# Order of the sync queue's expert-output stores and second-round slot loads in the routed FFN

A Trainium2 kernel in raw Bass, reviewed for correctness before it was run.

## The reference

~~~python
import numpy as np
import jax
import jax.numpy as jnp
def _softmax(x, axis=-1):
    return jax.nn.softmax(x, axis=axis)
def _gelu(x):
    return jax.nn.gelu(x, approximate=True)
def _silu(x):
    return jax.nn.silu(x)
def _sigmoid(x):
    return jax.nn.sigmoid(x)
def _layernorm(x, axis=-1, eps=1e-05):
    m = jnp.mean(x, axis=axis, keepdims=True)
    v = jnp.var(x, axis=axis, keepdims=True)
    return (x - m) / jnp.sqrt(v + eps)
def _scatter_add(tgt, idx, src, axis=0):
    return tgt.at[idx].add(src)
def _segment_sum(src, seg, n):
    return jax.ops.segment_sum(src, seg, n)
kernel_name = 'mk_audio_tower_d1_tok_aud1d512_r4_2ed2b3'
def setup_inputs(seed: int=0):
    np.random.seed(seed)
    _w = jnp.asarray
    def _rec_inputs():
        import jax
        import jax.numpy as jnp
        _rk = jax.random.key(seed)
        x = -0.00238186 + 1.00146 * jax.random.normal(jax.random.fold_in(_rk, 1), (64, 5000), jnp.float32)
        return x
    x = _rec_inputs()
    def _L0_tok_setup():
        import jax, jax.numpy as jnp
        import numpy as np
        B, E, G, P = (8, 16, 5000, 128)
        MASK_DENSITY = 0.1
        key = jax.random.key(seed)
        k_x, k_w, k_m = jax.random.split(key, 3)
        x = jax.random.normal(k_x, (B, G), dtype=jnp.float32)
        weight = jax.random.normal(k_w, (E, G, P), dtype=jnp.float32) * 0.01
        bias = jnp.zeros((E, P), dtype=jnp.float32)
        mask = (jax.random.uniform(k_m, (G, P)) < MASK_DENSITY).astype(jnp.float32)
        return {'x': x, 'weight': weight, 'bias': bias, 'mask': mask}
    _L0_tok_all = _L0_tok_setup()
    _L0_tok_in = {k: v for k, v in _L0_tok_all.items() if k in ('weight', 'bias', 'mask')}
    del _L0_tok_all
    def _L0_attn_setup():
        import jax, jax.numpy as jnp
        import numpy as np
        D_MODEL = 128
        N_HEADS = 8
        DH = D_MODEL // N_HEADS
        Q_PROJ = D_MODEL // 2
        KV_PROJ = 2 * D_MODEL // 3
        ROPE_DIM = D_MODEL // 8
        R = ROPE_DIM // N_HEADS
        THETA = 10000.0
        EPS = 1e-05
        B, S = (2, 512)
        def layernorm(x, g, b):
            m = jnp.mean(x, axis=-1, keepdims=True)
            v = jnp.var(x, axis=-1, keepdims=True)
            return (x - m) * jax.lax.rsqrt(v + EPS) * g + b
        def rope_cos_sin(seq_len, dtype):
            inv_freq = THETA ** (-jnp.arange(0, R, 2, dtype=jnp.float32) / R)
            ang = jnp.arange(seq_len, dtype=jnp.float32)[:, None] * inv_freq
            cos = jnp.concatenate([jnp.cos(ang), jnp.cos(ang)], axis=-1)
            sin = jnp.concatenate([jnp.sin(ang), jnp.sin(ang)], axis=-1)
            return (cos.astype(dtype), sin.astype(dtype))
        def apply_rope(x, cos, sin):
            x1, x2 = jnp.split(x, 2, axis=-1)
            rot = jnp.concatenate([-x2, x1], axis=-1)
            return x * cos + rot * sin
        def _reference_tuple_inner(x, W_dq, W_uq, W_qr, W_dkv, W_ukv, W_kr, W_o, q_ln_g, q_ln_b, kv_ln_g, kv_ln_b):
            b, s, d = x.shape
            cq = layernorm(x @ W_dq, q_ln_g, q_ln_b)
            Q = (cq @ W_uq).reshape(b, s, N_HEADS, DH).transpose(0, 2, 1, 3)
            Qr = (cq @ W_qr).reshape(b, s, N_HEADS, R).transpose(0, 2, 1, 3)
            cos, sin = rope_cos_sin(s, x.dtype)
            Qr = apply_rope(Qr, cos, sin)
            q = jnp.concatenate([Q, Qr], axis=-1)
            ckv = layernorm(x @ W_dkv, kv_ln_g, kv_ln_b)
            KV = ckv @ W_ukv
            K, V = (KV[..., :D_MODEL], KV[..., D_MODEL:])
            K = K.reshape(b, s, N_HEADS, DH).transpose(0, 2, 1, 3)
            Kr = (x @ W_kr).reshape(b, s, N_HEADS, R).transpose(0, 2, 1, 3)
            Kr = apply_rope(Kr, cos, sin)
            k = jnp.concatenate([K, Kr], axis=-1)
            v = V.reshape(b, s, N_HEADS, DH).transpose(0, 2, 1, 3)
            scale = 1.0 / jnp.sqrt(jnp.asarray(DH + R, x.dtype))
            scores = jnp.einsum('bhqd,bhkd->bhqk', q, k) * scale
            mask = jnp.tril(jnp.ones((s, s), dtype=bool))
            scores = jnp.where(mask, scores, jnp.finfo(scores.dtype).min)
            attn = jax.nn.softmax(scores, axis=-1)
            out = jnp.einsum('bhqk,bhkd->bhqd', attn, v)
            out = out.transpose(0, 2, 1, 3).reshape(b, s, d)
            return (out @ W_o.T, ckv)
        key = jax.random.key(seed)
        ks = jax.random.split(key, 9)
        p = lambda k, shape: 0.01 * jax.random.normal(k, shape, jnp.float32)
        return {'x': jax.random.normal(ks[0], (B, S, D_MODEL), jnp.float32), 'W_dq': p(ks[1], (D_MODEL, Q_PROJ)), 'W_uq': p(ks[2], (Q_PROJ, D_MODEL)), 'W_qr': p(ks[3], (Q_PROJ, ROPE_DIM)), 'W_dkv': p(ks[4], (D_MODEL, KV_PROJ)), 'W_ukv': p(ks[5], (KV_PROJ, 2 * D_MODEL)), 'W_kr': p(ks[6], (D_MODEL, ROPE_DIM)), 'W_o': p(ks[7], (D_MODEL, D_MODEL)), 'q_ln_g': jnp.ones((Q_PROJ,), jnp.float32), 'q_ln_b': jnp.zeros((Q_PROJ,), jnp.float32), 'kv_ln_g': jnp.ones((KV_PROJ,), jnp.float32), 'kv_ln_b': jnp.zeros((KV_PROJ,), jnp.float32)}
    _L0_attn_all = _L0_attn_setup()
    _L0_attn_in = {k: v for k, v in _L0_attn_all.items() if k in ('W_dq', 'W_uq', 'W_qr', 'W_dkv', 'W_ukv', 'W_kr', 'W_o', 'q_ln_g', 'q_ln_b', 'kv_ln_g', 'kv_ln_b')}
    del _L0_attn_all
    def _L0_ffn_setup():
        import jax, jax.numpy as jnp
        import numpy as np
        E = 64
        K = 2
        D = 128
        H = 64
        NSH = 2
        ROUTE_SCALE = 2.5
        CAP = 256
        STD = 0.02
        key = jax.random.key(seed)
        ks = jax.random.split(key, 8)
        x = jax.random.normal(ks[0], (4, 512, D), dtype=jnp.float32)
        gate_w = jax.random.normal(ks[1], (E, D), dtype=jnp.float32) * STD
        w1 = jax.random.normal(ks[2], (E, D, H), dtype=jnp.float32) * STD
        w3 = jax.random.normal(ks[3], (E, D, H), dtype=jnp.float32) * STD
        w2 = jax.random.normal(ks[4], (E, H, D), dtype=jnp.float32) * STD
        sw1 = jax.random.normal(ks[5], (D, H * NSH), dtype=jnp.float32) * STD
        sw3 = jax.random.normal(ks[6], (D, H * NSH), dtype=jnp.float32) * STD
        sw2 = jax.random.normal(ks[7], (H * NSH, D), dtype=jnp.float32) * STD
        return {'x': x, 'gate_w': gate_w, 'w1': w1, 'w3': w3, 'w2': w2, 'sw1': sw1, 'sw3': sw3, 'sw2': sw2}
    _L0_ffn_all = _L0_ffn_setup()
    _L0_ffn_in = {k: v for k, v in _L0_ffn_all.items() if k in ('gate_w', 'w1', 'w3', 'w2', 'sw1', 'sw3', 'sw2')}
    del _L0_ffn_all
    return {'x': x, 'L0_tok_weight': _L0_tok_in['weight'], 'L0_tok_bias': _L0_tok_in['bias'], 'L0_tok_mask': _L0_tok_in['mask'], 'L0_attn_W_dq': _L0_attn_in['W_dq'], 'L0_attn_W_uq': _L0_attn_in['W_uq'], 'L0_attn_W_qr': _L0_attn_in['W_qr'], 'L0_attn_W_dkv': _L0_attn_in['W_dkv'], 'L0_attn_W_ukv': _L0_attn_in['W_ukv'], 'L0_attn_W_kr': _L0_attn_in['W_kr'], 'L0_attn_W_o': _L0_attn_in['W_o'], 'L0_attn_q_ln_g': _L0_attn_in['q_ln_g'], 'L0_attn_q_ln_b': _L0_attn_in['q_ln_b'], 'L0_attn_kv_ln_g': _L0_attn_in['kv_ln_g'], 'L0_attn_kv_ln_b': _L0_attn_in['kv_ln_b'], 'L0_ffn_gate_w': _L0_ffn_in['gate_w'], 'L0_ffn_w1': _L0_ffn_in['w1'], 'L0_ffn_w3': _L0_ffn_in['w3'], 'L0_ffn_w2': _L0_ffn_in['w2'], 'L0_ffn_sw1': _L0_ffn_in['sw1'], 'L0_ffn_sw3': _L0_ffn_in['sw3'], 'L0_ffn_sw2': _L0_ffn_in['sw2']}
def reference(x, L0_tok_weight, L0_tok_bias, L0_tok_mask, L0_attn_W_dq, L0_attn_W_uq, L0_attn_W_qr, L0_attn_W_dkv, L0_attn_W_ukv, L0_attn_W_kr, L0_attn_W_o, L0_attn_q_ln_g, L0_attn_q_ln_b, L0_attn_kv_ln_g, L0_attn_kv_ln_b, L0_ffn_gate_w, L0_ffn_w1, L0_ffn_w3, L0_ffn_w2, L0_ffn_sw1, L0_ffn_sw3, L0_ffn_sw2):
    import jax
    import jax.numpy as jnp
    def _L0_tok_ref(x, weight, bias, mask):
        import jax, jax.numpy as jnp
        import numpy as np
        B, E, G, P = (8, 16, 5000, 128)
        MASK_DENSITY = 0.1
        W = weight * mask[None, :, :]
        out = jnp.einsum('bg,egp->bep', x, W)
        return out + bias[None, :, :]
    def _L0_attn_ref(x, W_dq, W_uq, W_qr, W_dkv, W_ukv, W_kr, W_o, q_ln_g, q_ln_b, kv_ln_g, kv_ln_b):
        import jax, jax.numpy as jnp
        import numpy as np
        D_MODEL = 128
        N_HEADS = 8
        DH = D_MODEL // N_HEADS
        Q_PROJ = D_MODEL // 2
        KV_PROJ = 2 * D_MODEL // 3
        ROPE_DIM = D_MODEL // 8
        R = ROPE_DIM // N_HEADS
        THETA = 10000.0
        EPS = 1e-05
        B, S = (2, 512)
        def layernorm(x, g, b):
            m = jnp.mean(x, axis=-1, keepdims=True)
            v = jnp.var(x, axis=-1, keepdims=True)
            return (x - m) * jax.lax.rsqrt(v + EPS) * g + b
        def rope_cos_sin(seq_len, dtype):
            inv_freq = THETA ** (-jnp.arange(0, R, 2, dtype=jnp.float32) / R)
            ang = jnp.arange(seq_len, dtype=jnp.float32)[:, None] * inv_freq
            cos = jnp.concatenate([jnp.cos(ang), jnp.cos(ang)], axis=-1)
            sin = jnp.concatenate([jnp.sin(ang), jnp.sin(ang)], axis=-1)
            return (cos.astype(dtype), sin.astype(dtype))
        def apply_rope(x, cos, sin):
            x1, x2 = jnp.split(x, 2, axis=-1)
            rot = jnp.concatenate([-x2, x1], axis=-1)
            return x * cos + rot * sin
        def _reference_tuple_inner(x, W_dq, W_uq, W_qr, W_dkv, W_ukv, W_kr, W_o, q_ln_g, q_ln_b, kv_ln_g, kv_ln_b):
            b, s, d = x.shape
            cq = layernorm(x @ W_dq, q_ln_g, q_ln_b)
            Q = (cq @ W_uq).reshape(b, s, N_HEADS, DH).transpose(0, 2, 1, 3)
            Qr = (cq @ W_qr).reshape(b, s, N_HEADS, R).transpose(0, 2, 1, 3)
            cos, sin = rope_cos_sin(s, x.dtype)
            Qr = apply_rope(Qr, cos, sin)
            q = jnp.concatenate([Q, Qr], axis=-1)
            ckv = layernorm(x @ W_dkv, kv_ln_g, kv_ln_b)
            KV = ckv @ W_ukv
            K, V = (KV[..., :D_MODEL], KV[..., D_MODEL:])
            K = K.reshape(b, s, N_HEADS, DH).transpose(0, 2, 1, 3)
            Kr = (x @ W_kr).reshape(b, s, N_HEADS, R).transpose(0, 2, 1, 3)
            Kr = apply_rope(Kr, cos, sin)
            k = jnp.concatenate([K, Kr], axis=-1)
            v = V.reshape(b, s, N_HEADS, DH).transpose(0, 2, 1, 3)
            scale = 1.0 / jnp.sqrt(jnp.asarray(DH + R, x.dtype))
            scores = jnp.einsum('bhqd,bhkd->bhqk', q, k) * scale
            mask = jnp.tril(jnp.ones((s, s), dtype=bool))
            scores = jnp.where(mask, scores, jnp.finfo(scores.dtype).min)
            attn = jax.nn.softmax(scores, axis=-1)
            out = jnp.einsum('bhqk,bhkd->bhqd', attn, v)
            out = out.transpose(0, 2, 1, 3).reshape(b, s, d)
            return (out @ W_o.T, ckv)
        return _reference_tuple_inner(x, W_dq, W_uq, W_qr, W_dkv, W_ukv, W_kr, W_o, q_ln_g, q_ln_b, kv_ln_g, kv_ln_b)[0]
    def _L0_ffn_ref(x, gate_w, w1, w3, w2, sw1, sw3, sw2):
        import jax, jax.numpy as jnp
        import numpy as np
        E = 64
        K = 2
        D = 128
        H = 64
        NSH = 2
        ROUTE_SCALE = 2.5
        CAP = 256
        STD = 0.02
        bs, slen, d = x.shape
        xf = x.reshape(-1, d)
        logits = xf @ gate_w.T
        scores = jax.nn.sigmoid(logits.astype(jnp.float32))
        top_scores, top_idx = jax.lax.top_k(scores, K)
        top_scores = top_scores / (top_scores.sum(-1, keepdims=True) + 1e-20)
        top_scores = top_scores * ROUTE_SCALE
        flat_e = top_idx.reshape(-1)
        x_pairs = jnp.repeat(xf, K, axis=0)
        oh = jax.nn.one_hot(flat_e, E, dtype=jnp.int32)
        pos = jnp.take_along_axis(jnp.cumsum(oh, axis=0), flat_e[:, None], axis=1)[:, 0] - 1
        buf = jnp.zeros((E, CAP, d), dtype=xf.dtype).at[flat_e, pos].set(x_pairs, mode='drop')
        h = jax.nn.silu(jnp.einsum('ecd,edh->ech', buf, w1)) * jnp.einsum('ecd,edh->ech', buf, w3)
        y = jnp.einsum('ech,ehd->ecd', h, w2)
        valid = (pos < CAP)[:, None]
        y_pairs = jnp.where(valid, y[flat_e, jnp.minimum(pos, CAP - 1)], 0.0)
        routed = (y_pairs.reshape(-1, K, d) * top_scores[..., None].astype(xf.dtype)).sum(axis=1)
        shared = jax.nn.silu(xf @ sw1) * (xf @ sw3) @ sw2
        return (shared + routed).reshape(bs, slen, d)
    h = _L0_tok_ref(x, L0_tok_weight, L0_tok_bias, L0_tok_mask)
    h = h + _L0_attn_ref(_layernorm(h, axis=-1), L0_attn_W_dq, L0_attn_W_uq, L0_attn_W_qr, L0_attn_W_dkv, L0_attn_W_ukv, L0_attn_W_kr, L0_attn_W_o, L0_attn_q_ln_g, L0_attn_q_ln_b, L0_attn_kv_ln_g, L0_attn_kv_ln_b)
    h = h + _L0_ffn_ref(_layernorm(h, axis=-1), L0_ffn_gate_w, L0_ffn_w1, L0_ffn_w3, L0_ffn_w2, L0_ffn_sw1, L0_ffn_sw3, L0_ffn_sw2)
    return h
_drawn_inputs = setup_inputs
def setup_inputs(seed=0):
    import zlib
    import numpy as np
    out = dict(_drawn_inputs(seed))
    spreads = {'L0_tok_bias': (0.0, 0.1),
     'L0_attn_q_ln_g': (1.0, 0.6),
     'L0_attn_q_ln_b': (0.0, 2.0),
     'L0_attn_kv_ln_g': (1.0, 0.6),
     'L0_attn_kv_ln_b': (0.0, 0.8)}
    factors = {'L0_attn_W_dq': 57.432,
     'L0_attn_W_uq': 200.0,
     'L0_attn_W_qr': 60.746,
     'L0_attn_W_kr': 61.065}
    for name, (base, spread) in spreads.items():
        noise = np.random.default_rng([zlib.crc32(name.encode()), seed]).standard_normal(out[name].shape)
        drawn = base * np.exp(spread * noise) if base else spread * noise
        out[name] = jnp.asarray(drawn.astype(out[name].dtype))
    for name, factor in factors.items():
        out[name] = (out[name] * factor).astype(out[name].dtype)
    return out
~~~

## The kernel before

This version deadlocked:

~~~text
DeadlockException: Deadlock detected!
simulate(): machine quiescent with 5 timeline(s) still parked — deadlock:
  core 0 I-187: parked on SemWait { wait: SyncWait { sync_type: semaphore, id: 197, ant_name: Some("y_copied"), wait_mode: sem_ge_imm, wait_value: Some(7), wait_reg: None }, receive_overhead_ns: 0 }
  core 0 I-2297: parked on SemWait { wait: SyncWait { sync_type: semaphore, id: 129, ant_name: Some("xs_in4"), wait_mode: sem_ge_imm, wait_value: Some(16), wait_reg: None }, receive_overhead_ns: 12 }
  core 0 I-3339: parked on SemWait { wait: SyncWait { sync_type: semaphore, id: 192, ant_name: Some("silu"), wait_mode: sem_ge_imm, wait_value: Some(9), wait_reg: None }, receive_overhead_ns: 11 }
  core 0 I-475: parked on SemWait { wait: SyncWait { sync_type: semaphore, id: 199, ant_name: Some("y_out_1"), wait_mode: sem_ge_imm, wait_value: Some(128), wait_reg: None }, receive_overhead_ns: 8 }
  core 0 I-870: parked on SemWait { wait: SyncWait { sync_type: semaphore, id: 189, ant_name: Some("xs_transposed"), wait_mode: sem_ge_imm, wait_value: Some(9), wait_reg: None }, receive_overhead_ns: 4 }
  Core 0: ACT waits for PE, PE waits for SP, SP waits for ACT.
  The program has branches, so an instruction said to be still to come may never run.
[cut]
~~~

Parts that the change does not touch are left out, as marked.

~~~python
import math
from contextlib import ExitStack
from itertools import islice
import numpy as np
import concourse.bass as bass
from concourse import mybir
ALU = mybir.AluOpType
ACT = mybir.ActivationFunctionType
AX = mybir.AxisListType
F32 = mybir.dt.float32
BF16 = mybir.dt.bfloat16
U32 = mybir.dt.uint32
I32 = mybir.dt.int32
P = 128
B, S, G, D = 64, 16, 5000, 128
NCH = 2 * B * (S // 2) // P
GC = G // P
GREM = G - GC * P
UC = GC // 3
UNITS = 6
RING = 2 * UNITS
NH, DH, R = 8, 16, 2
DK = DH + R
QP, KVP, RD = D // 2, 2 * D // 3, D // 8
E, H = 64, 64
SLOTS, SLOTS2 = 64, 32
NCH1 = 5
DIRECT = NCH - 2
ROWS = (E * SLOTS, E * SLOTS2)
PAIRS = E // 2
PG = 4
GROUPS1, GROUPS = ROWS[0] // (PG * P), sum(ROWS) // (PG * P)
ROUTE_SCALE = 2.5
CAP = 256
GATHERED_EARLY = 4
WREM = 16
LEAD = 3
SCATTERED = {4: (0,), 5: (1,), 6: (2, 3), 7: (4,)}
HELD = 4
POOL_SHARE = (3, 3)
VECTOR_SHARE = (2, 1, 1, 1, 1)
EPS = 1e-5
NEG = -3.0e38
SCALE = 1.0 / math.sqrt(DK)
FAR = 100000.0
C_ID, C_IOTA, C_COS, C_SIN, C_PAR, C_W = 0, 128, 192, 208, 224, 226
C_QKV = 2 * P
M_BEFORE, M_UPTO, M_SAME, M_W = 0, P, 2 * P, 3 * P
def EXPERTS(g):
    slots = SLOTS if g < GROUPS1 else SLOTS2
    count = PG * P // slots
    return (g if g < GROUPS1 else g - GROUPS1) * count, count, slots
def X_BANK(i):
    return (0, 3, 4, 6, 0)[i]
def T_BANK(g):
    return 2 if g < GROUPS1 else (0, 2)[g % 2]
def U_BANK(g):
    return 5 if g == 1 else 1 if g < GROUPS1 else (1, 5)[g % 2]
def M_BANK(g):
    return 4 if g < GROUPS1 else (3, 4)[g % 2]
def Y_BANK(g):
    return 7 if g < GROUPS1 else (7, 6)[g % 2]
def S_BANK(i):
    return ((1, 5, 7), (0, 2, 3))[i]
def A_BANK(j):
    return {NCH - 2: 0, NCH - 1: 5}.get(j, 6)
def MASK_BANK(t):
    return (5, 7, 2)[t]
def SPLIT(t):
    return HELD + (2, 2, 4)[t]
def QUARTER(t, n):
    edges = (0, HELD, SPLIT(t), 10, UC)
    return edges[n], edges[n + 1]
def MID_TILE(g):
    return 4 if g == GROUPS1 - 1 else g % 2 + (0 if g < GROUPS1 else 2)
def shape_constants():
    c = np.zeros((P, C_W), np.float32)
    c[:, C_ID:C_ID + P] = np.eye(P)
    c[:, C_IOTA:C_IOTA + E] = np.arange(E)
    c[:, C_COS:C_COS + S] = np.cos(np.arange(S))
    c[:, C_SIN:C_SIN + S] = np.sin(np.arange(S))
    c[:, C_PAR:C_PAR + 2] = np.arange(P)[:, None] // SLOTS == np.arange(2)[None]
    return c
def order_masks():
    half, batch = np.arange(P) // B, np.arange(P) % B
    m = np.zeros((P, M_W), np.float32)
    m[:, M_BEFORE:M_BEFORE + P] = batch[:, None] < batch[None, :]
    m[:, M_UPTO:M_UPTO + P] = batch[:, None] <= batch[None, :]
    m[:, M_SAME:M_SAME + P] = batch[:, None] * 2 + half[:, None] < batch[None, :] * 2 + half[None, :]
    return m
def tower_kernel(nc, x, tok_w, tok_b, tok_mask, W_dq, W_uq, W_qr, W_dkv, W_ukv, W_kr, W_o,
                 q_ln_g, q_ln_b, kv_ln_g, kv_ln_b, gate_w, w1, w3, w2, sw1, sw3, sw2, consts, masks, out):
    with ExitStack() as ctx:
        def sb(name, shape, dt=F32):
            return ctx.enter_context(nc.sbuf_tensor(name, shape, dt))
        def sem(name):
            return ctx.enter_context(nc.semaphore(name))
        xs_dram, ys_dram = ([nc.dram_tensor(f"expert_{name}_{r + 1}", (ROWS[r], D), F32, kind="Internal").ap()
                             for r in range(2)] for name in ("inputs", "outputs"))
        bank = [ctx.enter_context(nc.psum_tensor(f"bank{i}", [P, 512], F32)) for i in range(8)]
        ring = sb("ring", [P, RING * UC * D])
        mask = sb("mask", [P, GC * D])
        w13 = sb("w13", [P, E, 2, H])
        w2p = sb("w2p", [P, PAIRS, D])
        xT = sb("xT", [P, GC * B])
        xrem = sb("xrem", [P, B])
        cst = sb("cst", [P, C_W])
        ltri = sb("ltri", [P, P], BF16)
        ones = sb("ones", [P, P], BF16)
        wproj = sb("wproj", [P, QP + KVP])
        wuq = sb("wuq", [P, D])
        wukv = sb("wukv", [P, 2 * D])
        lnp = sb("lnp", [P, 4])
        woT = sb("woT", [P, D])
        gwT = sb("gwT", [P, E])
        rope_in = sb("rope_in", [P, 2, RD])
        wkr = sb("wkr", [P, S, R, NH])
        wqr = sb("wqr", [P, S, R, NH])
        half = sb("half", [P, 2])
        shift = sb("shift", [P, 2])
        offset = sb("offset", [P, 2])
        hres = sb("hres", [P, NCH, D])
        xf = sb("xf", [P, NCH, D])
        xfT = sb("xfT", [P, NCH * P])
        xnT = sb("xnT", [P, P])
        oT = sb("oT", [P, P])
        stats = sb("stats", [P, 4, 6])
        warm = sb("warm", [P, 1])
        mv = sb("mv", [P, 4, 2])
        rstd = sb("rstd", [P, 4])
        qkn = sb("qkn", [P, QP + KVP])
        cqT = sb("cqT", [P, P])
        ckvT = sb("ckvT", [P, P])
        kcat = sb("kcat", [P, S, NH, DK])
        vcat = sb("vcat", [P, D, S])
        qcat = sb("qcat", [P, NH, DK])
        prod = sb("prod", [P, S * NH * DK])
        sc = sb("sc", [P, S * NH])
        mx = sb("mx", [P, 3, NH])
        o = sb("o", [P, D])
        top = sb("top", [P, NCH, 8])
        topi = sb("topi", [P, NCH, 8], U32)
        ew = sb("ew", [P, 3, NCH, 2])
        wts = sb("wts", [P, NCH, 2])
        msel = sb("msel", [P, NCH, E], BF16)
        flag = sb("flag", [P, 2])
        flag_i = sb("flag_i", [P, 1], I32)
        rank = sb("rank", [P, 2])
        slot = sb("slot", [P, NCH, 2])
        s_idx = sb("scatter_index", [P, NCH, 2], U32)
        g_idx = sb("gather_index", [P, NCH, 2], U32)
        wrem = w2p[0:GREM + 1, 0:S, :]
        def ring_view(a, n):
            return ring[:, a:a + n]
        xs = ring_view(0, sum(ROWS) * D // P).rearrange("p (i d) -> p i d", d=D)
        ys = ring_view(6144, sum(ROWS) * D // P).rearrange("p (i d) -> p i d", d=D)
        yg = ring_view(12288, 2 * NCH * D).rearrange("p (i d) -> p i d", d=D)
        xsT = [ring_view(14336 + 512 * i, 512) for i in range(2)]
        hT = [ring_view(15360 + 512 * i, 512) for i in range(2)]
        sil = [ring_view(16384 + 256 * i, 256).rearrange("p (i h) -> p i h", h=H) for i in range(2)]
        sw13 = ring_view(16896, 2 * D).rearrange("p (a d) -> p a d", a=2)
        sw2s = ring_view(17152, D)
        fin = ring_view(17280, NCH * D).rearrange("p (j d) -> p j d", d=D)
        ssil, shs = ring_view(18304, 512), ring_view(18816, 512)
        hm = [mask[:, a:a + 512].rearrange("p (i d) -> p i d", d=D) for a in (0, 512, 1024, 1536, 4096)]
        gt = [mask[:, 3072 + 512 * i:3584 + 512 * i].rearrange("p (i h) -> p i h", h=2 * H) for i in range(2)]
        xst = w13[0:B].rearrange("p e a h -> p (e a h)")[:, 0:G]
        zeros = w13[:].rearrange("p e a h -> p (e a h)")[:, 6144:8192]
        wo, gw, mrem = hres[:, NCH - 1, :], hres[:, NCH - 2, :], hres[:, NCH - 3, :]
        xn = qkn[:, 0:D]
        rjunk = prod[:, 0:2 * E].rearrange("p (k e) -> p k e", k=2)
        m_in = ring_view(0, M_W)
        m_bf = ring_view(512, M_W // 2).bitcast(BF16)
        sel_bf = ring_view(1024, NCH * E // 2).bitcast(BF16).rearrange("p (j e) -> p j e", e=E)
        pick = ring_view(1536, E)
        gates = ring_view(2048, NCH * E).rearrange("p (j e) -> p j e", e=E)
        f_sil = ring_view(3072, 2 * H).rearrange("p (a h) -> p a h", h=H)
        f_mid = ring_view(3328, 2 * H)
        f_midT = ring_view(3584, P)
        def far(j):
            return bank[A_BANK(j)][:, 2 * P:2 * P + 2]
        def raw(j):
            return bank[A_BANK(j)][:, 0:(2 * j + 2) * NH]
        def o_raw(j):
            return bank[A_BANK(j)][:, P:P + D]
        more = [bank[1][:, 0:2 * D], bank[1][:, 2 * D:4 * D], bank[4][:]]
        query = bank[3][:, C_QKV:C_QKV + D].rearrange("p (h d) -> p h d", d=DH)
        query_rope = bank[3][:, C_QKV + D:C_QKV + D + RD].rearrange("p (r h) -> p h r", r=R)
        ident = cst[:, C_ID:C_ID + P]
        iota = cst[:, C_IOTA:C_IOTA + E]
        s_x, s_cst, s_rem, s_mrem = sem("x_in"), sem("cst_in"), sem("rem_in"), sem("mrem_in")
        s_pw, s_qw, s_tw, s_sw = sem("proj_w_in"), sem("qkv_w_in"), sem("turned_w_in"), sem("shared_w_in")
        s_mask = [sem(f"mask_in{t}") for t in range(3)]
        s_ring = [sem(f"ring_in{i}") for i in range(RING)]
        s_w13, s_w2 = sem("w13_in"), sem("w2_in")
        s_xs = [sem(f"xs_in{i}") for i in range(GROUPS // 2)]
        s_ones, s_onesx, s_ltri, s_zsrc, s_zero = (sem("ones_set"), sem("ones_row_set"), sem("ltri_set"),
                                                   sem("zero_source"), [sem("slots_zeroed_1"), sem("slots_zeroed_2")])
        s_xTp, s_xTs, s_wTp, s_wT, s_rope = (sem("x_transposed"), sem("xT_copied"), sem("w_transposed"),
                                             sem("wT_copied"), sem("rope_turned"))
        s_masked, s_pmask, s_remm, s_tok = sem("piece_masked"), sem("unit_masked_pool"), sem("rem_masked"), sem("third_summed")
        s_held = sem("mask_held")
        s_hres = sem("h_kept")
        s_var_h, s_var_qk, s_var_h2 = sem("variance_h"), sem("variance_qk"), sem("variance_h2")
        s_rstd_h, s_rstd_qk, s_rstd_h2 = sem("rstd_h"), sem("rstd_qk"), sem("rstd_h2")
        s_off = sem("norm_offset")
        s_xn, s_xnT, s_xnTs, s_proj = sem("xn"), sem("xn_transposed"), sem("xnT_copied"), sem("projected")
        s_qkn, s_qkT, s_qkTs, s_qkv, s_kv = (sem("qk_normed"), sem("qk_transposed"), sem("qkT_copied"), sem("qkv"),
                                             sem("qkv_copied"))
        s_prod, s_v = sem("keys_times_query"), sem("values")
        s_sc, s_p, s_o, s_oT, s_oTs, s_att = (sem("scores"), sem("probs"), sem("heads"), sem("o_transposed"),
                                              sem("oT_copied"), sem("attended"))
        s_xf, s_xfT, s_xfTs, s_gate = sem("xf"), sem("xf_transposed"), sem("xfT_copied"), sem("gate_logits")
        s_sel, s_rank, s_slot, s_scat = (sem("selected"), sem("ranked"), sem("slots"),
                                                  [sem("scattered_1"), sem("scattered_2")])
        s_top, s_exp, s_gidx = sem("top2"), sem("top2_exp"), sem("gather_slots")
        s_sh1, s_ssil, s_shs, s_sh2, s_shared = (sem("shared_up"), sem("shared_silu"), sem("shared_mid"),
                                                 sem("shared_down"), sem("shared_added"))
        s_t1, s_xsT, s_m1, s_sil, s_hm, s_t2, s_hT, s_m2, s_ys = (
            sem("xs_transposed"), sem("xsT_copied"), sem("up"), sem("silu"), sem("mid"), sem("mid_transposed"),
            sem("midT_copied"), sem("down"), sem("y_copied"))
        s_hmz = sem("mid_zeroed")
        s_yout = [sem("y_out_1"), sem("y_out_2")]
        s_yg = [sem(f"y_gathered{j}") for j in range(NCH)]
        s_fin, s_out = sem("final"), sem("out")
        s_total, s_flag = sem("expert_totals"), sem("flag")
        s_fm, s_fsel, s_fpos, s_fgate = sem("order_masks_in"), sem("full_selected"), sem("full_positions"), sem("full_gates")
        s_f1, s_fsil, s_fmid, s_ft, s_fT, s_f2, s_facc = (sem("full_up"), sem("full_silu"), sem("full_mid"),
            sem("full_transposed"), sem("full_midT"), sem("full_down"), sem("full_added"))
        s_fg = sem("full_product")
        s_dve, s_pool = sem("vector_chain"), sem("gpsimd_chain")
        tw = tok_w[:, 0:GC * P, :].rearrange("e (p c) n -> e p (c n)", c=GC)
        tm = tok_mask[0:GC * P, :].rearrange("(p c) n -> p (c n)", c=GC)
        def both(j, t, a, b):
            r = (j % 2) * UNITS + 2 * t
            return ring[:, r * UC * D:(r + 2) * UC * D].rearrange("p (u f) -> p u f", u=2)[:, :, a * D:b * D]
        def unit(j, q, a=0, b=UC):
            r = (j % 2) * UNITS + q
            return ring[:, (r * UC + a) * D:(r * UC + b) * D]
        block = ctx.enter_context(nc.Block())
        @block.sync
        def _(sp):
            for j in range(NCH):
                for q in range(UNITS):
                    t, par = q // 2, q % 2
                    if j == 0 and par == 0:
                        sp.dma_start(mask[:, t * UC * D:(t + 1) * UC * D],
                                     tm[:, t * UC * D:(t + 1) * UC * D]).then_inc(s_mask[t], 16)
                    if j >= 2:
                        sp.wait_ge(s_tok, 3 * (j - 2) + t + 1)
                    sp.dma_start(unit(j, q), tw[2 * j + par, :, t * UC * D:(t + 1) * UC * D]).then_inc(
                        s_ring[(j % 2) * UNITS + q], 16)
                    if j == 0 and q == 0:
                        sp.dma_start(xst, x).then_inc(s_x, 16)
                    if j == 0 and q == UNITS - 1:
                        sp.dma_start(wrem[0:GREM], tok_w[:, GC * P:G, :].rearrange("e g n -> g e n")).then_inc(s_rem, 16)
                        sp.dma_start(wrem[GREM:GREM + 1], tok_b.rearrange("(a e) n -> a e n", a=1)).then_inc(s_rem, 16)
                        sp.dma_start(mrem[0:GREM, :], tok_mask[GC * P:G, :]).then_inc(s_mrem, 16)
                    if j == 1 and q == UNITS - 1:
                        sp.dma_start(wproj[:, 0:QP], W_dq).then_inc(s_pw, 16)
                        sp.dma_start(wproj[:, QP:QP + KVP], W_dkv).then_inc(s_pw, 16)
                        sp.dma_start(rope_in[:, 0, :], W_kr).then_inc(s_pw, 16)
                        sp.dma_start(rope_in[0:QP, 1, :], W_qr).then_inc(s_pw, 16)
                        sp.dma_start(wuq[0:QP, :], W_uq).then_inc(s_qw, 16)
                        sp.dma_start(wukv[0:KVP, :], W_ukv).then_inc(s_qw, 16)
                        for i, (v, n) in enumerate(((q_ln_g, QP), (q_ln_b, QP), (kv_ln_g, KVP), (kv_ln_b, KVP))):
                            sp.dma_start(lnp[0:n, i:i + 1], v.rearrange("(n a) -> n a", a=1)).then_inc(s_qw, 16)
                        sp.dma_start(wo, W_o).then_inc(s_tw, 16)
                        sp.dma_start(gw[0:E, :], gate_w).then_inc(s_tw, 16)
            sp.wait_ge(s_xTp, 5)
            sp.wait_ge(s_zero[0], 32)
            sp.wait_ge(s_zero[1], 16)
            sp.dma_start(w13[:, :, 0, :], w1.rearrange("e d h -> d e h")).then_inc(s_w13, 16)
            sp.dma_start(w13[:, :, 1, :], w3.rearrange("e d h -> d e h")).then_inc(s_w13, 16)
            def load_w2(par, rows, pairs):
                a, b = rows
                sp.dma_start(w2p[64 * par + a:64 * par + b, pairs[0]:pairs[1]],
                             w2[par + 2 * pairs[0]:2 * pairs[1]:2, a:b].rearrange("i h d -> h i d")).then_inc(s_w2, 16)
            load_w2(1, (0, H), (0, PAIRS))
            load_w2(0, (WREM, H), (0, PAIRS))
            load_w2(0, (0, WREM), (S, PAIRS))
            def load_slots(r, i):
                t = 8 * i - (PG * GROUPS1 if r else 0)
                sp.dma_start(xs[:, 8 * i:8 * i + 8, :],
                             xs_dram[r][P * t:P * (t + 8), :].rearrange("(i p) d -> p i d", p=P)).then_inc(s_xs[i], 16)
            def store_group(g):
                r, t = (0, PG * g) if g < GROUPS1 else (1, PG * (g - GROUPS1))
                sp.wait_ge(s_ys, g + 1)
                sp.dma_start(ys_dram[r][P * t:P * (t + PG), :].rearrange("(i p) d -> p i d", p=P),
                             ys[:, PG * g:PG * g + PG, :]).then_inc(s_yout[r], 16)
            sp.wait_ge(s_tok, 3 * (NCH - 1))
            sp.wait_ge(s_scat[0], 16 * 2 * NCH1)
            for i in range(GROUPS1 // 2):
                load_slots(0, i)
            sp.wait_ge(s_tok, 3 * NCH)
            load_w2(0, (0, WREM), (0, S))
            sp.dma_start(sw13[:, 0, :], sw1).then_inc(s_sw, 16)
            sp.dma_start(sw13[:, 1, :], sw3).then_inc(s_sw, 16)
            sp.dma_start(sw2s, sw2).then_inc(s_sw, 16)
            for g in range(GROUPS1):
                store_group(g)
            sp.wait_ge(s_scat[1], 16 * 2 * (NCH - NCH1))
            for i in range(GROUPS1 // 2, GROUPS // 2):
                load_slots(1, i)
            for g in range(GROUPS1, GROUPS):
                store_group(g)
            def write_out():
                for i in range(NCH // 2):
                    sp.wait_ge(s_fin, 2 * i + 2)
                    for par in range(2):
                        sp.dma_start(out[:, 4 * i + par:4 * i + 4:2, :],
                                     fin[64 * par:64 * par + 64, 2 * i:2 * i + 2, :]).then_inc(s_out, 16)
            write_out()
            sp.wait_ge(s_out, 16 * NCH)
            full = sp.value_load(flag_i[0:1, 0:1], min_val=0, max_val=1)
            with sp.If(full == 1):
                sp.wait_ge(s_yout[0], 16 * GROUPS1)
                sp.dma_start(m_in, masks).then_inc(s_fm, 16)
                sp.wait_ge(s_facc, 1 + NCH * PAIRS)
                for par in range(2):
                    sp.dma_start(out[:, par::2, :], fin[64 * par:64 * par + 64]).then_inc(s_out, 16)
                sp.wait_ge(s_out, 16 * (NCH + 2))
        @block.gpsimd
        def _(pool):
            pool.memset(half[:], -0.5).then_inc(s_pool, 1)
            pool.memset(zeros, 0.0).then_inc(s_zsrc, 1)
            pool.wait_ge(s_ones, 1)
            pool.affine_select(out=ltri[:], in_=ones[:], pattern=[[1, P]], compare_op=ALU.is_ge, fill=0.0,
                               base=-1, channel_multiplier=-1).then_inc(s_ltri, 1)
            pool.wait_ge(s_pool, 1)
            def root(s_var, n, a, b, s_rstd):
                pool.wait_ge(s_var, n)
                pool.tensor_tensor(rstd[:, a:b], mv[:, a:b, 1], half[:, 0:b - a], ALU.pow).then_inc(s_rstd, 1)
            pieces = iter([(j, q) for j in range(NCH) for q in range(UNITS)])
            def mask_pieces(n):
                for j, q in islice(pieces, n):
                    pool.wait_ge(s_ring[(j % 2) * UNITS + q], 16 * (j // 2 + 1))
                    if j == 0:
                        pool.wait_ge(s_mask[q // 2], 16)
                    m = (q // 2) * UC
                    pool.tensor_tensor(unit(j, q, SPLIT(q // 2), UC), unit(j, q, SPLIT(q // 2), UC), mask[:, (m + SPLIT(q // 2)) * D:(m + UC) * D],
                                       ALU.mult).then_inc(s_pmask, 1)
            def root_h(j):
                root(s_var_h, j + 1, 0, 1, s_rstd_h)
            def root_qk(j):
                root(s_var_qk, j + 1, 1, 3, s_rstd_qk)
            def root_h2(j):
                root(s_var_h2, j + 1, 3, 4, s_rstd_h2)
            def scatter(j):
                if j == 0:
                    pool.wait_ge(s_zero[0], 32)
                if j == NCH1:
                    pool.wait_ge(s_zero[1], 16)
                pool.wait_ge(s_slot, j + 1)
                for k in range(2):
                    pool.indirect_dma_start(
                        out=xs_dram[j // NCH1], out_offset=bass.IndirectOffsetOnAxis(ap=s_idx[:, j, k:k + 1], axis=0),
                        in_=xf[:, j, :], in_offset=None, bounds_check=ROWS[j // NCH1] - 1, oob_is_err=False).then_inc(s_scat[j // NCH1], 16)
            for c in range(NCH):
                b, d = c - 2, c - 3
                mask_pieces(POOL_SHARE[0])
                if d >= 0:
                    root_h2(d)
                if b >= 0:
                    root_qk(b)
                mask_pieces(POOL_SHARE[1])
                if c >= 1:
                    root_h(c - 1)
                for j in SCATTERED.get(c, ()):
                    scatter(j)
            def mid(g):
                pool.wait_ge(s_sil, g + 1)
                if g >= 2:
                    pool.wait_ge(s_t2, g - 1)
                pool.tensor_tensor(hm[g % 2].rearrange("p i (a h) -> p i a h", a=2),
                                   sil[g % 2].rearrange("p i (a h) -> p i a h", a=1).to_broadcast([P, PG, 2, H]),
                                   gt[g % 2].rearrange("p i (a h) -> p i a h", a=2), ALU.mult).then_inc(s_hm, 1)
            pool.wait_ge(s_held, 4)
            pool.wait_ge(s_masked, 6)
            pool.wait_ge(s_pmask, UNITS * NCH)
            for i in (4, 2, 3):
                pool.memset(hm[i], 0.0).then_inc(s_hmz, 1)
            root_qk(NCH - 2)
            root_h(NCH - 1)
            root_qk(NCH - 1)
            root_h2(NCH - 3)
            mid(0)
            mid(1)
            mid(2)
            root_h2(NCH - 2)
            mid(3)
            scatter(NCH - 3)
            root_h2(NCH - 1)
            mid(4)
            scatter(NCH - 2)
            mid(5)
            scatter(NCH - 1)
            mid(6)
            def gather(j):
                r = j // NCH1
                for k in range(2):
                    pool.indirect_dma_start(
                        out=yg[:, 2 * j + k, :], out_offset=None, in_=ys_dram[r],
                        in_offset=bass.IndirectOffsetOnAxis(ap=g_idx[:, j, k:k + 1], axis=0),
                        bounds_check=ROWS[r] - 1, oob_is_err=False).then_inc(s_yg[j], 16)
            pool.wait_ge(s_gidx, 2)
            pool.wait_ge(s_yout[0], 16 * GROUPS1)
            for j in range(GATHERED_EARLY):
                gather(j)
            pool.wait_ge(s_ys, GROUPS)
            for j in range(GATHERED_EARLY, NCH1):
                gather(j)
            pool.wait_ge(s_yout[1], 16 * (GROUPS - GROUPS1))
            for j in range(NCH1, NCH):
                gather(j)
        @block.scalar
        def _(act):
            act.dma_start(cst[:], consts).then_inc(s_cst, 16)
            def hold_mask(t):
                act.wait_ge(s_mask[t], 16)
                act.copy(bank[MASK_BANK(t)][:], mask[:, t * UC * D:(t * UC + HELD) * D]).then_inc(s_held, 1)
            hold_mask(0)
            hold_mask(1)
            for i in range(5):
                act.wait_ge(s_xTp, i + 1)
                w = min(8, GC - 8 * i) * B
                act.copy(xT[:, 512 * i:512 * i + w], bank[X_BANK(i)][:, 0:w]).then_inc(s_xTs, 1)
            act.wait_ge(s_onesx, 1)
            act.copy(xrem[0:GREM, :], bank[X_BANK(4)][0:GREM, 448:512]).then_inc(s_xTs, 1)
            hold_mask(2)
            act.wait_ge(s_xTs, 6)
            for t in range(3):
                last = act.copy(more[t], mask[:, (t * UC + HELD) * D:(t * UC + SPLIT(t)) * D])
            last.then_inc(s_held, 1)
            def keep_h(j):
                act.wait_ge(s_tok, 3 * j + 3)
                act.copy(hres[:, j, :], bank[0][:, 0:D]).then_inc(s_hres, 1)
            offsets = [0]
            def norm(out, v, i):
                act.mul(offset[:, i:i + 1], shift[:, i:i + 1], rstd[:, 3 * i:3 * i + 1]).then_inc(s_off, 1)
                offsets[0] += 1
                act.wait_ge(s_off, offsets[0])
                return act.activation(out, v, ACT.Identity, bias=offset[:, i:i + 1], scale=rstd[:, 3 * i:3 * i + 1])
            def norm_h(j):
                act.wait_ge(s_rstd_h, j + 1)
                if j >= 1:
                    act.wait_ge(s_qkT, j)
                norm(xn, hres[:, j, :], 0).then_inc(s_xn, 1)
            def norm_xf(j):
                act.wait_ge(s_rstd_h2, j + 1)
                norm(xf[:, j, :], hres[:, j, :], 1).then_inc(s_xf, 1)
            def copy_xnT(j):
                act.wait_ge(s_xnT, j + 1)
                act.copy(xnT[:], bank[3][:, 0:P]).then_inc(s_xnTs, 1)
            def copy_qkv(j):
                turned_qk(j)
                heads_k(j)
                heads_v(j)
            def turned_qk(j):
                act.wait_ge(s_qkT, j + 1)
                act.activation(cqT[0:QP, :], bank[3][0:QP, 0:P], ACT.Identity, bias=lnp[0:QP, 1:2], scale=lnp[0:QP, 0:1])
                act.activation(ckvT[0:KVP, :], bank[3][0:KVP, P:2 * P], ACT.Identity,
                               bias=lnp[0:KVP, 3:4], scale=lnp[0:KVP, 2:3]).then_inc(s_qkTs, 1)
            def heads_k(j):
                act.wait_ge(s_qkv, j + 1)
                act.copy(kcat[:, 2 * j:2 * j + 2, :, DH:DK].rearrange("p a h r -> p a r h"),
                         bank[3][:, C_QKV + D + RD:C_QKV + D + 3 * RD].rearrange("p (a r h) -> p a r h", a=2, r=R))
                if j >= DIRECT:
                    act.copy(qcat[:, :, 0:DH], query)
                    act.copy(qcat[:, :, DH:DK], query_rope)
                act.copy(kcat[:, 2 * j:2 * j + 2, :, 0:DH],
                         bank[3][:, 0:2 * D].rearrange("p (a h d) -> p a h d", a=2, d=DH)).then_inc(s_kv, 1)
            def heads_v(j):
                act.wait_ge(s_v, j + 1)
                act.copy(vcat[:, :, 2 * j:2 * j + 2].rearrange("p f a -> p a f"),
                         bank[3][:, 0:2 * D].rearrange("p (a f) -> p a f", a=2)).then_inc(s_kv, 1)
            def probs(j):
                n = 2 * j + 2
                act.wait_ge(s_sc, j + 1)
                act.activation(raw(j), sc[:, 0:n * NH], ACT.Exp, scale=SCALE).then_inc(s_p, 1)
            def copy_oT(j):
                act.wait_ge(s_oT, j + 1)
                act.copy(oT[:], bank[A_BANK(j)][:, 0:P]).then_inc(s_oTs, 1)
            def copy_xfT(j):
                act.wait_ge(s_xfT, j + 1)
                act.copy(xfT[:, P * j:P * j + P], bank[A_BANK(j)][:, 256:384]).then_inc(s_xfTs, 1)
            for c in range(NCH):
                a, b, d = c - 1, c - 2, c - 3
                if c == 2:
                    act.wait_ge(s_qw, 16 * 6)
                if c == 2:
                    act.wait_ge(s_wTp, 1)
                    act.copy(woT[:], bank[6][:, 0:D]).then_inc(s_wT, 1)
                    act.copy(gwT[:], bank[6][:, D:D + E]).then_inc(s_wT, 1)
                if a >= 0:
                    keep_h(a)
                if c == 3:
                    act.wait_ge(s_zsrc, 1)
                    for i in range(2):
                        act.dma_start(xs_dram[0].rearrange("(p r) d -> p (r d)", p=P)[:, 2048 * i:2048 * (i + 1)],
                                      zeros).then_inc(s_zero[0], 16)
                if c == 5:
                    act.dma_start(xs_dram[1].rearrange("(p r) d -> p (r d)", p=P), zeros).then_inc(s_zero[1], 16)
                if d >= 0:
                    copy_oT(d)
# ... lines 506 to 607 left out
            copy_y(7)
            for g in range(GROUPS1, GROUPS + 2):
                if g < GROUPS:
                    silu(g)
                if g + 2 < GROUPS:
                    copy_xsT(g + 2)
                if GROUPS1 < g <= GROUPS:
                    copy_midT(g - 1)
                if g >= GROUPS1 + 2:
# ... lines 617 to 631 left out
        def _(pe):
# ... lines 633 to 816 left out
            def shared_up(i):
                if i == 0:
                    pe.wait_ge(s_sw, 48)
                    pe.wait_ge(s_hm, GROUPS)
                for a in range(2):
                    last = pe.matmul(bank[S_BANK(i)[a]][:], sw13[:, a, :], xfT[:, 512 * i:512 * i + 512], start=True, stop=True)
                last.then_inc(s_sh1, 1)
            def shared_down(i):
                pe.wait_ge(s_shs, i + 1)
                pe.wait_ge(s_ys, GROUPS - 1)
                for c in range(4):
                    last = pe.matmul(bank[S_BANK(i)[2]][:, c * D:(c + 1) * D], shs[:, c * P:(c + 1) * P], sw2s, start=True, stop=True)
# ... lines 829 to 890 left out
            down(7)
            for g in range(GROUPS1, GROUPS + 2):
                if g < GROUPS:
                    up(g)
                if GROUPS1 < g <= GROUPS:
                    turn_mid(g - 1)
                if g >= GROUPS1 + 2:
                    down(g - 2)
                if g + 2 < GROUPS:
                    turn_xs(g + 2)
            shared_up(0)
# ... lines 902 to 905 left out
            with pe.If(full == 1):
                pe.wait_ge(s_fsel, NCH)
                pe.wait_ge(s_ys, GROUPS)
                for j in range(NCH):
                    if j >= 1:
# ... lines 911 to 927 left out
        def _(dve):
# ... lines 929 to 1171 left out
            dve.tensor_scalar(flag_i[:], flag[:, 0:1], float(SLOTS), None, ALU.is_gt).then_inc(s_flag, 1)
            for g in range(GROUPS1, GROUPS):
                mid(g)
            shared_mid(0)
# ... lines 1176 to 1217 left out
_INS = ['x', 'L0_tok_weight', 'L0_tok_bias', 'L0_tok_mask', 'L0_attn_W_dq', 'L0_attn_W_uq', 'L0_attn_W_qr', 'L0_attn_W_dkv',
        'L0_attn_W_ukv', 'L0_attn_W_kr', 'L0_attn_W_o', 'L0_attn_q_ln_g', 'L0_attn_q_ln_b', 'L0_attn_kv_ln_g',
        'L0_attn_kv_ln_b', 'L0_ffn_gate_w', 'L0_ffn_w1', 'L0_ffn_w3', 'L0_ffn_w2', 'L0_ffn_sw1', 'L0_ffn_sw3', 'L0_ffn_sw2']
_OUTS = [((B, S, D), 'float32')]
def kernel(**inputs):
# ... lines 1223 to 1228 left out
    for name in _INS:
        a = _np.ascontiguousarray(inputs[name])
        arrays[f"in_{name}_dram"] = a
        args.append(nc.dram_tensor(f"in_{name}_dram", a.shape, _mybir.dt.from_np(a.dtype), kind="ExternalInput").ap())
    for name, c in (("consts_dram", shape_constants()), ("masks_dram", order_masks())):
        arrays[name] = c
        args.append(nc.dram_tensor(name, c.shape, _mybir.dt.from_np(c.dtype), kind="ExternalInput").ap())
    for i, (shape, dtype) in enumerate(_OUTS):
        dt = _mybir.dt.from_np(_np.dtype(dtype))
        args.append(nc.dram_tensor(f"out_{i}_dram", shape, dt, kind="ExternalOutput").ap())
# ... lines 1239 to 1243 left out
~~~

## The change

The sync engine feeds the expert FFN in two rounds: it loads gathered token slots for PE and stores each finished group of expert outputs to DRAM. The change stores only the first six groups of round one, then waits for the second scatter and loads the round-two slots, and stores groups 6 to 11 afterwards. PE can then transpose round-two inputs while the last two round-one groups are still draining. This removes the circular wait between the sync queue, PE and ACT that the previous order had.

~~~diff
--- before.py
+++ after.py
@@ -34,8 +34,9 @@
 CAP = 256
 GATHERED_EARLY = 4
 WREM = 16
 LEAD = 3
+STORED_FIRST = 6
 SCATTERED = {4: (0,), 5: (1,), 6: (2, 3), 7: (4,)}
 HELD = 4
 POOL_SHARE = (3, 3)
 VECTOR_SHARE = (2, 1, 1, 1, 1)
@@ -296,14 +297,14 @@
             load_w2(0, (0, WREM), (0, S))
             sp.dma_start(sw13[:, 0, :], sw1).then_inc(s_sw, 16)
             sp.dma_start(sw13[:, 1, :], sw3).then_inc(s_sw, 16)
             sp.dma_start(sw2s, sw2).then_inc(s_sw, 16)
-            for g in range(GROUPS1):
+            for g in range(STORED_FIRST):
                 store_group(g)
             sp.wait_ge(s_scat[1], 16 * 2 * (NCH - NCH1))
             for i in range(GROUPS1 // 2, GROUPS // 2):
                 load_slots(1, i)
-            for g in range(GROUPS1, GROUPS):
+            for g in range(STORED_FIRST, GROUPS):
                 store_group(g)
             def write_out():
                 for i in range(NCH // 2):
                     sp.wait_ge(s_fin, 2 * i + 2)
~~~

## The check

The check is the build for the chip, then a run in the instruction-level simulator with its race detector on. The run must end, and the outputs must be finite and agree with the reference within bounds. The ways it can end:

A. it passes
B. a data race: two accesses to the same memory (SBUF, PSUM or DRAM) that nothing orders, a PSUM bank conflict among them
C. a semaphore race: a wait that different increments can meet, or an increment or clear that is not ordered with a wait and can change what the wait sees
D. deadlock or hang: instructions wait on each other for ever, whether the build finds the cycle, the simulator stops, or the run times out
E. NaN or inf turns up in an output or on the way
F. wrong values: finite, but they differ from the reference by more than the check allows
G. a read of memory that was never written or still holds another tile's data, or an access out of bounds
H. the build refuses the kernel: no space, an operand or instruction that the hardware rules do not allow, or a check of the builder such as low-precision accumulation
I. the chip stops the program with an error

## The review, before the run

**Constants.** `ROWS` is (4096, 2048), so `GROUPS1` = 8 and `GROUPS` = 12. `NCH` = 8 and `NCH1` = 5. Groups 8 and 9 need `s_xs[4]`; groups 10 and 11 need `s_xs[5]`.

**The old cycle.** SP was parked on `y_copied` >= 7, which is `store_group(6)`. PE was parked on `xs_in4`, which is `turn_xs(8)`. ACT was parked on `xs_transposed` >= 9, which is `copy_xsT(8)`, ahead of its copy of group 6. SP had passed `store_group(5)`, so `s_ys` was exactly 6.

**Is six the right count?** The new first loop needs `s_ys` up to 6, which the stopped run reached without any round-two load. Seven would close the cycle again.

Next SP waits for `s_scat[1]` >= 16·2·3 = 96. Pool issues scatters 5, 6 and 7 before its wait `s_yout[0]` >= 128, where the old run stopped. All six scatter DMAs were therefore issued without help from SP's later program. SP then issues both `load_slots(1, i)` before any further `s_ys` wait, so PE gets `xs_in4` and `xs_in5`.

**Later cycles.**
- The ACT tail does silu 8–11, `copy_xsT` 10–11, `copy_midT` 8–11 and y 8–11. PE does up, `turn_mid`, down and `turn_xs` over the same ranges.
- At g=9 PE runs `up(9)`, `turn_mid(8)`, `turn_xs(11)`, while ACT runs `silu(9)`, `copy_xsT(11)`, then `copy_midT(8)`. `turn_mid(8)` needs DVE `mid(8)`, which needs `silu(8)` from the trip before. No loop closes.
- SP's remaining waits on `s_ys`, 7 to 12, have no SP operation behind them once both loads are issued.
- Pool's remaining waits of 128 on `s_yout[0]` and 64 on `s_yout[1]` follow from those stores; its wait for 12 on `s_ys` is the same one that `store_group(11)` has.

**Semaphore totals.** Eight stores go to `s_yout[0]` (128) and four to `s_yout[1]` (64), because `store_group` chooses by g, not by loop. Pool and the fallback branch wait only for full totals. The Trainium skill's "DMA: Bandwidth & Descriptors" page warns that partial counts shared by DMAs in flight prove nothing; no partial count is used here. The two slot loads have separate semaphores.

**SBUF.**
- The round-two loads write `ring` 4096–6144. Before that it held token weights, last read before `s_tok` = 24, which SP has already waited for.
- `ys` is 6144–12288 with 512 columns per group and no reuse, so late stores of groups 6 and 7 read bytes nobody overwrites.
- `yg`, `xsT`, `hT`, `sil` and the shared weights all start at 12288 or above.
- Fallback scratch ends at 3712, clear of the new loads. `m_in` still waits for all eight round-one stores.

**DRAM.** `xs_dram[1]` is zeroed before scatter 5 (`s_zero[1]`) and read only after all six scatters. Each `ys_dram` half is gathered only after all its stores. Every row is written, so no gather meets unwritten memory.

**PSUM.**
- `turn_xs(8)` uses bank 0, formerly `A_BANK(6)`. The load behind it depends on scatters 6 and 7, hence on `s_slot`, which follows the routing work of those chunks.
- `turn_xs(9)` uses bank 2 after `copy_xsT(7)`; the stopped run had already finished `silu(7)`.
- `shared_up(0)` takes banks 1 and 5 after `s_hm` >= 12.
- `shared_down(0)` takes bank 7 after `s_ys` >= 11, which covers group 10, the bank's last user.
- Banks 0, 2 and 3 for `S_BANK(1)` are free by the same chain.

**Numerics, shapes, build.** No operand, shape or arithmetic changes; the same DMAs appear in a different order. The unused-slot zeros are untouched.

**Least trust.** The tail the old run never reached: groups 8–11, the shared expert, and the gathers overlapping PE. Its bodies are partly out of view. A DVE read of expert totals in a bank that a round-two matmul reuses would be a race that the deadlock had hidden. The visible waits and bank tables give no sign of one.

Chances: A 0.77, B 0.08, C 0.03, D 0.06, E 0.01, F 0.03, G 0.01, H 0.005, I 0.005.

Forecast: A.

## The result

The version passed the check. It also gave the right result on a Trainium2 chip.

## Why

**The cycle that stood before, in code order.** `turn_xs(8)` waits for `xs_in4` at 16, and that increment comes from `load_slots(1, 4)`.

- SP: in the old order, SP had eight `store_group` calls and the wait on `s_scat[1]` in front of that load. It was parked on `y_copied` at 7, which is `store_group(6)`, so the load was still ahead of it.
- PE: it was parked on `xs_in4`.
- ACT: it was parked on `xs_transposed` at 9, which is `copy_xsT(8)`.

The count 7 still had to come from ACT, and the tool closes the ring: "ACT waits for PE, PE waits for SP, SP waits for ACT." The ACT lines that put `copy_xsT(8)` before the copy of group 6 are left out above. The stop itself shows that order.

**Why six is enough.** SP had passed `store_group(5)`, so `s_ys` reached 6 with no round-two load issued. The new first loop, `for g in range(STORED_FIRST):`, asks for no more than that.

The next wait is `sp.wait_ge(s_scat[1], 16 * 2 * (NCH - NCH1))`, which is 96. Pool issues scatters 5, 6 and 7 before `pool.wait_ge(s_yout[0], 16 * GROUPS1)`. The stopped run had Pool parked on that later wait, `y_out_1` at 128. All six scatter DMAs had therefore been issued without any help from stores 6 and 7. SP then reaches both loads, and the ring is open.

**The stores still add up.** The second loop starts at `STORED_FIRST`, so each group from 0 to 11 is stored once. `store_group` picks its DRAM half and its semaphore from `g`, not from the loop it stands in. `s_yout[0]` thus ends at 8 · 16 = 128 and `s_yout[1]` at 4 · 16 = 64, the values Pool waits for. Once both loads are out, `s_ys` from 7 to 12 needs nothing that SP issues later.

**Memory.** The loads fill columns 4096 to 6144 of `ring`, and `ys` fills 6144 to 12288 with 512 columns for each group. A late store of group 6 or 7 reads columns that no other group's output uses. The older token weights in those columns are done by `sp.wait_ge(s_tok, 3 * NCH)`. In DRAM, each load of `xs_dram[1]` still stands behind the full scatter count. Each gather from `ys_dram` stands behind stores of the rows it can reach.

**Small slips that would break it (not run).**
- With `STORED_FIRST` at 7, SP would wait for `s_ys` at 7 before the load, and the same ring would close.
- With the second loop left at `range(GROUPS1, GROUPS)`, groups 6 and 7 would never be stored. `s_yout[0]` would stop at 96, and Pool would wait for 128 for ever.
- With the loads moved ahead of the `s_scat[1]` wait, they would race the scatters into `xs_dram[1]`.

**What is not settled.** Neither result says whether the branch `sp.If(full == 1)` was taken. Many bodies of the FFN tail are left out above. For those, the pass with the race detector on is the evidence, not a reading of the lines. Whether a number below six would also work was not run.

## On a chip

The check's race detector looks for a PSUM bank conflict that nothing orders. The Trainium skill's page "PSUM — Partial Sum Buffer" says the hardware answers such a conflict with an error rather than a stall. A simulator pass does not show the chip's own timing. Here the version also gave the right result on a Trainium2 chip. No repeated chip runs are shown.

## The review in hindsight

The forecast was right. The deciding step was reading the parked waits of the earlier stop as a progress record: "SP had passed `store_group(5)`, so `s_ys` was exactly 6." Together with Pool's position past scatters 5 to 7, that showed every wait in front of the new place of the loads to be one whose count the old run had already reached or, for `s_scat[1]`, whose scatters it had already issued. The check that the later `s_ys` waits "have no SP operation behind them once both loads are issued" then ruled out a second ring through those waits. The `s_fin` waits that follow them on SP were not discussed.

One step was thin. "Banks 0, 2 and 3 for `S_BANK(1)` are free by the same chain" was stated, not worked out. By the bank tables, `shared_up(1)` writes banks 0 and 2, which `turn_xs(10)` and `turn_xs(11)` used before. `s_hm` at 12 needs every mid, hence `up(10)` and `up(11)`, which need what was copied out of those banks. `shared_down(1)` writes bank 3, which `turn_mid(10)` used before, and `down(10)`, which needs the copy out of it, stands ahead of `shared_up(0)` on PE. The waits inside `up` and `down` and the call of `shared_up(1)` are left out above, so the claim could not be fully closed from the lines shown. The run found no conflict.

## What to carry to other kernels

When an in-order queue both feeds a pipeline and drains it, place each feed ahead of any drain that depends on that feed, through data or through another engine's program order, and keep the waits that guard the memory the feed reads and writes. A deadlock report names the wait at which each engine is parked: work out from these what each engine had already passed or issued, and check that every wait now in front of the moved instruction could already be met in that run. After splitting a loop in two, add up the trips again and compare each semaphore's total with the waits on it.
